# A change to a kernel

A Trainium2 kernel in raw Bass. Each change is traced through the code before it is run; then its result is given, and at the end why.

## The inputs

From the reference program:

~~~python
kernel_name = 'mk_gnn_preln_d4_gnn_r32_41ba97'
~~~

The reference program's inputs, by name, type and shape:

~~~text
x: float32 [3125, 128]
src: int32 [103125]
dst: int32 [103125]
edge_attr_64: float32 [103125, 64]
edge_type_100: int32 [103125]
L0_gnn_msg_w1: float32 [192, 128]
L0_gnn_msg_b1: float32 [128]
L0_gnn_msg_w2: float32 [128, 128]
L0_gnn_msg_b2: float32 [128]
L0_gnn_upd_w1: float32 [256, 128]
L0_gnn_upd_b1: float32 [128]
L0_gnn_upd_w2: float32 [128, 128]
L0_gnn_upd_b2: float32 [128]
L1_gnn_W: float32 [128, 128]
L1_gnn_attn: float32 [256]
L1_gnn_rel_emb: float32 [100, 1]
L2_gnn_W: float32 [128, 128]
L2_gnn_b: float32 [128]
L3_gnn_W_self: float32 [128, 128]
L3_gnn_b_self: float32 [128]
L3_gnn_W_neigh: float32 [128, 128]
L3_gnn_b_neigh: float32 [128]
~~~

## The kernel

This version passes the check below. Parts that the changes do not touch are left out, as marked.

~~~python
from contextlib import ExitStack
import concourse.bass as bass
from concourse import mybir
F32 = mybir.dt.float32
F16 = mybir.dt.float16
BF16 = mybir.dt.bfloat16
I32 = mybir.dt.int32
ALU = mybir.AluOpType
ACT = mybir.ActivationFunctionType
AX = mybir.AxisListType
ds = bass.ds
P = 128
D = 128
N = 3125
NT = -(-N // P)
# ... lines 16 to 18 left out
E = 103125
EC = -(-E // P)
ER = E - (P - 1) * EC
NREL = 100
BINS = NT * NT
ROW = D + 4
CH = 13
NCH = EC // CH
assert EC % (2 * CH) == 0
G = 4
RING = 8
BUFS = 4
SUMS = 4
LOOPS = ((E + BINS * P) // P + NT * (G - 1)) // G * G // (G * RING)
TT = LOOPS * RING * G
TCOL = -(-TT // P)
DUMMY = NT * P * NT
QP = 32
# ... lines 37 to 46 stand in the diff
BANK = 512
CUTS = [(a, min(a + BANK, NP)) for a in range(0, NP, BANK)]
INTERNAL = "Internal"
def back(i, k, n):
    return (i + (k - n) // RING if (k - n) // RING else i), (k - n) % RING
def loads(nc, engine, ap, top):
    return nc.values_load_multi_w_load_instructions(
        ap, engines=[engine], min_val=0, max_val=top,
        skip_runtime_bounds_check_because="the table counts bins: its values are in range by construction")[1]
class Chain:
    def __init__(self, eng, sem, count=None):
        self.eng, self.sem, self.value = eng, sem, [0] if count is None else count
    def __call__(self, ins):
        ins.then_inc(self.sem, 1)
        self.value[0] += 1
# ... lines 62 to 68 stand in the diff
    with ExitStack() as top:
        def tsb(name, shape, dt=F32):
            return top.enter_context(nc.sbuf_tensor(name, shape, dt))
        def sem(name):
            return top.enter_context(nc.semaphore(name))
# ... lines 74 to 88 left out
        S = tsb("S", [P, NT + 1, D + 1])
# ... lines 90 to 102 left out
        tmem = msb("tile_tables", [P, 3 * TT])
        tilei = tmem[0:1, :].bitcast(I32).rearrange("p (k t) -> p k t", k=3)
        keep = msb("keep", [P, TT])
# ... lines 106 to 110 left out
        with ExitStack() as srt:
            def sb(name, shape, dt=F32):
                return srt.enter_context(nc.sbuf_tensor(name, shape, dt))
# ... lines 114 to 124 left out
            zrow = sb("zrow", [P, BLK, ROW])
            s_cl = sem("padding_cleared")
            offs = sb("offs", [P, NT])
            incb = sb("incb", [P, BINS])
            kidx = sb("kidx", [P, 3, TCOL])
            cnt = sb("cnt", [NT, 8, NT])
# ... lines 131 to 145 stand in the diff
            s_st = sem("p_tables_stored")
            s_pn = sem("p_projected")
            s_pa = sem("p_parts_by_act")
            s_pp = sem("p_rests_by_dve")
            fullr = nc.dram_tensor("padding_tiles", [NT, WHOLE * (G - 1)], I32, kind=INTERNAL).ap()
            assert G == 4 and BINS % PADP == 0
            first_part, second_part, first_rest, third_part = ({} for _ in range(4))
            for n in range(NQ + 1):
# ... lines 154 to 162 stand in the diff
                NS = -(-EC // SUB)
                PW = P - 16
                def fb(name, shape, dt=F32):
                    return ctx.enter_context(nc.sbuf_tensor(name, shape, dt))
                raw = tmem[:, 0:3 * EC].bitcast(I32).rearrange("p (k c) -> p k c", k=3)
                hi = tmem[:, 3 * EC:5 * EC].bitcast(I32).rearrange("p (k c) -> p k c", k=2)
# ... lines 169 to 174 left out
                wraw = [fb("wraw%d" % k, [P, P]) for k in range(2)]
                wturn = fb("wturn", [P, 2, P])
                b2col = fb("b2col", [P, 1])
                at = fb("at", [P, 2])
                dcol = fb("dcol", [P, 3], I32)
                dcolf = fb("dcolf", [P, 3])
                iotam = fb("iotam", [P, 4, QP])
                iotaj = fb("iotaj", [P, 4, QP])
                sums25 = fb("sums25", [P, NT])
                same = fb("same", [P, P])
# ... lines 185 to 194 stand in the diff
                tp = ctx.enter_context(nc.psum_tensor("ln_tp0", [P, 2, BANK], F32))
                px = ctx.enter_context(nc.psum_tensor("pn_px", [P, 2, BANK], F32))
                wt = ctx.enter_context(nc.psum_tensor("w_tp", [P, 4, P], F32))
                s_ix = sem("p_indices")
                s_xl = sem("p_nodes")
                s_ld = sem("p_weights")
                s_pd = sem("p_padding")
                s_z = sem("p_zero_row")
# ... lines 203 to 207 left out
                s_dv = sem("p_counts_to_pe")
# ... lines 209 to 213 left out
                def _(sp):
                    sp.wait_ge(s_pd, 4)
                    for k, a in enumerate((src, dst, et)):
                        row = (1, 0, 2)[k]
                        av = a[0:(P - 1) * EC].rearrange("(p c) -> p c", c=EC)
                        sp.dma_start(raw[0:PW, row, :], av[0:PW, :]).then_inc(s_ix, 16)
                        sp.dma_start(raw[PW:P - 1, row, :], av[PW:P - 1, :]).then_inc(s_ix, 16)
                        sp.dma_start(raw[P - 1:P, row, 0:ER], a[(P - 1) * EC:E].rearrange("(p c) -> p c", p=1)).then_inc(s_ix, 16)
# ... lines 222 to 228 left out
                    sp.dma_start(c1col[:], c1.rearrange("(d a) -> d a", a=1)).then_inc(s_ld, 16)
                    sp.dma_start(b2col[:], b2.rearrange("(d a) -> d a", a=1)).then_inc(s_ld, 16)
                    sp.dma_start(c2bc[:], c2.partition_broadcast(P)).then_inc(s_ld, 16)
                    sp.dma_start(b1bc[:], b1.partition_broadcast(P)).then_inc(s_ld, 16)
# ... lines 233 to 243 stand in the diff
                    act.dma_start(X[:, 0:NT - 1, :], x[0:(NT - 1) * P, :].rearrange("(t p) d -> p t d", p=P)).then_inc(s_xl, 16)
                    act.dma_start(X[0:NR, NT - 1, :], x[(NT - 1) * P:N, :]).then_inc(s_xl, 16)
                    act.wait_ge(s_z, 2)
                    for k in range(1, BLK // ZR):
                        nc.scalar.activation(zrow[:, k * ZR:(k + 1) * ZR, :], zrow[:, 0:ZR, :], ACT.Copy)
# ... lines 249 to 273 left out
                    for k, name in enumerate(("WsT", "WnT")):
# ... lines 275 to 281 left out
                    act.dma_start(rowinc.rearrange("(a b) -> a b", a=NT), cnt[:, 6, :]).then_inc(s_st, 16)
                    act.wait_ge(s_dv, 4)
                    act.dma_start(padr.rearrange("k (s d) -> s k d", s=NT), pout[:]).then_inc(s_st, 16)
                    act.dma_start(fullr, fout[:]).then_inc(s_st, 16)
                @block.gpsimd
                def _(pool):
                    def line(out, pattern, base=0, step=0):
                        return nc.gpsimd.iota(out, pattern=pattern, base=base, channel_multiplier=step,
                                              allow_small_or_imprecise_dtypes=True)
                    nc.gpsimd.memset(zrow[:, 0:ZR, :], 0.0).then_inc(s_z, 1)
                    pool.wait_ge(s_z, 1)
                    nc.gpsimd.memset(zrow[:, 0:ZR, D:D + 2], -1.0).then_inc(s_z, 1)
                    line(dcol[:, 0:1], [[0, 1]], step=1)
                    line(iotam[:], [[0, 4], [1, QP]])
                    line(iotaj[:], [[1, 4], [0, QP]])
                    line(iota25[:], [[1, NT]])
                    line(rep32[:], [[1, QP], [0, SUB]])
                    line(rep25[:], [[1, NT], [0, SUB]])
                    nc.gpsimd.memset(ident[:], 0.0).then_inc(s_z, 1)
                    pool.wait_ge(s_z, 3)
                    nc.gpsimd.affine_select(out=ident[:], in_=ident[:], compare_op=ALU.not_equal, fill=1.0, base=0,
                                            pattern=[[-1, P]], channel_multiplier=1)
                    nc.gpsimd.memset(runs[:], 0.0).then_inc(s_con, 1)
                    line(iota32[:], [[1, QP]])
                    line(edges[:], [[NT, NT]], base=NT)
# ... lines 307 to 318 stand in the diff
                                            pattern=[[1, P]], channel_multiplier=-1)
                    nc.gpsimd.tensor_copy(identh[:], ident[:]).then_inc(s_con, 1)
                    nc.gpsimd.memset(PN[:, NT, :, :], 0.0)
                    pool.wait_ge(s_ld, 16 * 19)
                    nc.gpsimd.memset(relt[:, 0:1], 0.0)
                @block.vector
                def _(dve):
                    link = Chain(dve, s_ch)
                    lnk = Chain(dve, s_ln["chain"])
                    def onehots(n):
# ... lines 329 to 332 left out
                        nc.vector.tensor_tensor(ohs[:, n % 2, :, 0:w], rep32[:, :, 0:w],
                                                tile[:, 1, c].unsqueeze(1).to_broadcast([P, QP, w]), ALU.is_equal)
                        nc.vector.tensor_tensor(ohd[:, n % 2, :, 0:w], rep25[:, :, 0:w],
                                                tile[:, 0, c].unsqueeze(1).to_broadcast([P, NT, w]),
                                                ALU.is_equal).then_inc(s_oh, 1)
                    nc.vector.memset(X[:, NT - 1, :], 0.0).then_inc(s_pd, 1)
                    nc.vector.memset(w1bb[:], 0.0).then_inc(s_pd, 1)
                    nc.vector.memset(raw[:, 2, ER:EC], 0).then_inc(s_pd, 1)
                    nc.vector.memset(raw[:, 0:2, ER:EC], NP - 1).then_inc(s_pd, 1)
                    nc.vector.memset(eps[:], EPS)
                    link(nc.vector.memset(ones[:], 1.0))
                    dve.wait_ge(s_xl, 32)
# ... lines 345 to 350 left out
                    dve.wait_ge(s_ix, 16 * 9)
                    link(nc.vector.tensor_single_scalar(hi[:], raw[:, 0:2, :], 7, ALU.logical_shift_right))
# ... lines 353 to 360 left out
                    link(nc.vector.tensor_single_scalar(raw[:, 0:2, :], raw[:, 0:2, :], P - 1, ALU.bitwise_and))
# ... lines 362 to 365 left out
                    nc.vector.scalar_tensor_tensor(binf[:], tile[:, 1, :], float(NT), tile[:, 0, :], ALU.mult, ALU.add)
                    dve.wait_ge(s_con, 2)
                    nc.vector.tensor_single_scalar(dcol[:, 1:2], dcol[:, 0:1], QP - 1, ALU.bitwise_and)
                    link(nc.vector.tensor_single_scalar(dcol[:, 2:3], dcol[:, 0:1], 5, ALU.logical_shift_right))
                    link(nc.vector.tensor_copy(dcolf[:], dcol[:]))
                    nc.vector.tensor_scalar(sums25[:], iota25[:], dcolf[:, 1:2], None, ALU.is_equal)
                    link(nc.vector.tensor_scalar(same[:], iotam[:].rearrange("p a b -> p (a b)"), dcolf[:, 1:2], None, ALU.is_equal))
# ... lines 373 to 375 left out
                    for d in range(NT):
                        v = runs[:].rearrange("p h (q d) -> p d (h q)", d=NT)[:, d, :]
                        last = nc.vector.tensor_tensor_scan(v, ones[:, 0:1].to_broadcast([P, 4 * NCH]), v, 0.0, ALU.mult, ALU.add)
                    last.then_inc(s_dv, 1)
# ... lines 380 to 386 stand in the diff
                    link(nc.vector.tensor_scalar(cnt[:, 7, 2:3], cnt[:, 3, NT - 1:NT], float(G - 1), None, ALU.add))
                    link(nc.vector.tensor_copy(cnti[:, 0, 0:1], cnt[:, 7, 2:3]))
                    link(nc.vector.tensor_single_scalar(cnti[:, 1, 0:1], cnti[:, 0, 0:1], -G, ALU.bitwise_and))
                    nc.vector.tensor_copy(cnt[:, 7, 0:1], cnti[:, 1, 0:1]).then_inc(s_dv, 1)
                    dve.wait_ge(s_tp, 2)
                    link(nc.vector.tensor_copy(cnt[:, 7, 1:2], wt[0:NT, 2, NT:NT + 1]))
                    link(nc.vector.tensor_scalar(cnt[:, 6, :], cnt[:, 3, :], cnt[:, 7, 1:2], None, ALU.add))
                    link(nc.vector.tensor_tensor(cnt[:, 3, :], cnt[:, 6, :], cnt[:, 2, :], ALU.subtract))
# ... lines 395 to 419 stand in the diff
                    dve.wait_ge(s_tp, 3)
                    nc.vector.tensor_copy(offs[:], wt[:, 3, 0:NT])
                @block.tensor
                def _(pe):
# ... lines 424 to 451 left out
                    nc.tensor.matmul(px[0:NT, 0, 2 * P:3 * P], b2col[:].to_broadcast([P, NT]), wl["u1b"][:], start=True,
# ... lines 453 to 456 left out
                    nc.tensor.matmul(wt[0:NT, 2, NT:NT + 1], later[0:NT, 0:NT], cnt[:, 7, 0:1], start=True, stop=True).then_inc(s_tp, 1)
                    pe.wait_ge(s_dv, 3)
                    nc.tensor.matmul(wt[:, 3, 0:NT], before[:], runs[:, NCH - 1, 3 * NT:4 * NT], start=True, stop=False)
                    nc.tensor.matmul(wt[:, 3, 0:NT], same[0:NT, :], cnt[:, 4, :], start=False, stop=True).then_inc(s_tp, 1)
            with ExitStack() as ctx:
# ... lines 462 to 470 left out
                BODIES = NCH // 2
# ... lines 472 to 475 left out
                rows = sb2("rows", [P, 2, CH, ROW])
# ... lines 477 to 483 left out
                posi = sb2("posi", [P, 2, CH], I32)
# ... lines 485 to 496 left out
                junk4 = unused[:, CH * P:CH * P + 4 * BINS].rearrange("p (j b) -> p j b", j=4)
                o = (CH * P + 4 * BINS) // 2 + 2
# ... lines 499 to 525 left out
                tili = sb2("tili", [P, 4, TCOL], I32)
                tilk = sb2("tilk", [P, TCOL])
                junk = sb2("junk", [P, 2 * TCOL])
                s_tc = sem("s_tile_chain")
                s_ts = sem("s_tiles_ready")
# ... lines 531 to 541 left out
                def load(eng, i, b, h):
                    c0 = (i * 2 + h) * CH
                    eav = ea[0:(P - 1) * EC, :].rearrange("(p c) d -> p c d", c=EC)
                    eng.dma_start(ef[0:PW, b, h, :, :], eav[0:PW, ds(c0, CH), :]).then_inc(s_row[b][h], 16)
                    eng.dma_start(ef[PW:P - 1, b, h, :, :], eav[PW:P - 1, ds(c0, CH), :]).then_inc(s_row[b][h], 16)
                def load_last(eng, i, b, h, n):
                    c0 = (P - 1) * EC + (i * 2 + h) * CH
# ... lines 549 to 565 stand in the diff
                        for b in range(2):
                            for h in range(2):
# ... lines 568 to 573 stand in the diff
                            load(sp, i, i % 2, h)
                            n = min(CH, ER - (i * 2 + h) * CH)
                            if n > 0:
                                load_last(sp, i, i % 2, h, n)
                            else:
                                load_last(sp, 0, i % 2, h, 1)
                @block.scalar
                def _(act):
                    act.wait_ge(s_pad, 1)
                    def first(g):
                        k = min(4, NT - 4 * g)
                        act.wait_ge(s_pn, g + 1)
                        nc.scalar.activation(PN[:, 4 * g:4 * g + k, 0, :], pe_q[:, g % 2, 0:k * P].rearrange("p (t d) -> p t d", d=D),
# ... lines 587 to 602 left out
                    def indices(i, h, first):
# ... lines 604 to 607 left out
                        nc.scalar.activation(rows[:, h, :, D:D + 2].rearrange("p c k -> p k c"),
                                             lo[:, :, ds((i * 2 + h) * CH, CH)], ACT.Copy)
                        nc.scalar.activation(rows[:, h, :, D + 2:D + 3].squeeze(2), relc[:, h, :], ACT.Copy).then_inc(s_idx, 1)
                    def step(i, first, final):
# ... lines 612 to 625 left out
                    step(0, True, False)
                    with act.Fori(1, BODIES - 1) as i:
                        step(i, False, False)
                    act.wait_ge(s_ts, 1)
                    act.dma_start(tilef.rearrange("(p j) -> p j", j=TCOL), tilk[:]).then_inc(s_to, 16)
                    act.dma_start(tiler.rearrange("k (p j) -> p k j", j=TCOL), tili[:, 0:3, :]).then_inc(s_to, 16)
                    step(BODIES - 1, False, True)
                    act.wait_ge(s_to, 32)
                    act.wait_ge(s_te, BODIES * PAIRS)
                    act.wait_ge(s_pos, 2 * BODIES)
                    act.dma_start(keep[:], tilef[0:TT].partition_broadcast(P)).then_inc(s_tl, 16)
                    for k in range(3):
                        act.dma_start(tilei[:, k, :], tiler[k:k + 1, 0:TT]).then_inc(s_tl, 16)
                    projected(BODIES - 1, PAIRS - 1)
# ... lines 640 to 646 left out
                def _(dve):
                    def begin(i, h, first):
                        n = i * 2 + h
                        c = ds(n * CH, CH)
# ... lines 651 to 657 left out
                        nc.vector.tensor_tensor(ohF[:, h, :, :], iota32[:].unsqueeze(1).to_broadcast([P, CH, QP]),
                                                tile[:, 1, c].unsqueeze(2).to_broadcast([P, CH, QP]), ALU.is_equal)
                        nc.vector.tensor_tensor(ohD[:, h, :, :], iota25[:].unsqueeze(1).to_broadcast([P, CH, NT]),
                                                tile[:, 0, c].unsqueeze(2).to_broadcast([P, CH, NT]), ALU.is_equal)
                        nc.vector.tensor_copy(loc[:, h, :], lo[:, 0, c])
                        for j in range(4):
                            b = slice(QP * j, QP * j + QP)
                            last = nc.vector.tensor_tensor(base[b, h, :, j, :], runs[b, ds(n, 1), :].rearrange("p a (q d) -> p (a q) d", d=NT),
                                                           offs[b, :].unsqueeze(1).to_broadcast([QP, 4, NT]), ALU.add)
                        last.then_inc(s_hv, 1)
                        dve.wait_ge(s_hv, n + 1)
                        for c in range(CH):
                            last = nc.vector.scalar_tensor_tensor(junkW[:, c, :], iotar[:], typc[:, h, c:c + 1], relt[:],
                                                                  ALU.is_equal, ALU.mult, accum_out=relc[:, h, c:c + 1])
                            if c in LOW:
                                a, b = LOW[c]
                                nc.vector.tensor_tensor(ohL[:, h, a:b, :], iotah[:].unsqueeze(1).to_broadcast([P, b - a, P]),
                                                        loc[:, h, a:b].unsqueeze(2).to_broadcast([P, b - a, P]), ALU.is_equal)
# ... lines 676 to 682 left out
                    def places(i, h):
                        n = i * 2 + h
                        for c in range(CH):
                            if c % 4 == 0:
                                dve.wait_ge(s_br, n * 4 + c // 4 + 1)
                            last = nc.vector.scalar_tensor_tensor(junkR[:, c, :], br[:, c // 4 % 2, c % 4, :], binc[:, h, c:c + 1],
                                                                  later[:], ALU.is_equal, ALU.mult, accum_out=rank[:, h, c:c + 1])
# ... lines 690 to 698 left out
                        nc.vector.scalar_tensor_tensor(posf[:, h, :], look[:, h, :], -1.0, rank[:, h, :], ALU.add,
                                                       ALU.subtract).then_inc(s_lc, 1)
                    link_t = Chain(dve, s_tc)
                    def tables(part):
# ... lines 703 to 711 stand in the diff
                                k, j = n // TCOL, n % TCOL
                                ins = nc.vector.tensor_scalar(junk4[:, j % 4, :], incb[:], kidx[:, k, j:j + 1], None, ALU.is_le,
                                                              ALU.add, accum_out=table[:, k, j:j + 1])
                                if j % 4 == 3:
                                    link(ins)
                            return
                        nc.vector.tensor_tensor(tilk[:], table[:, 0, :], table[:, 1, :], ALU.is_equal)
                        link(nc.vector.tensor_tensor(table[:, 2, :], table[:, 2, :], table[:, 1, :], ALU.is_equal))
# ... lines 720 to 723 left out
                        link(nc.vector.scalar_tensor_tensor(table[:, 1, :], table[:, 3, :], -float(NT), table[:, 1, :],
# ... lines 725 to 727 left out
                        nc.vector.scalar_tensor_tensor(junk[:, 0:TCOL], table[:, 3, :], float(P * NT), table[:, 1, :],
                                                       ALU.mult, ALU.add)
                        link(nc.vector.tensor_copy(tili[:, 2, :], kidx[:, 1, :]))
                        link(nc.vector.tensor_single_scalar(tili[:, 3, :], tili[:, 2, :], SUMS * G - 1, ALU.bitwise_and))
                        link(nc.vector.tensor_copy(table[:, 0, :], tili[:, 3, :]))
                        link(nc.vector.tensor_scalar(table[:, 0, :], table[:, 0, :], float(DUMMY), None, ALU.add))
                        link(nc.vector.tensor_tensor(junk[:, TCOL:2 * TCOL], table[:, 0, :], junk[:, 0:TCOL], ALU.subtract))
                        link(nc.vector.tensor_tensor(junk[:, TCOL:2 * TCOL], junk[:, TCOL:2 * TCOL], table[:, 2, :], ALU.mult))
                        nc.vector.tensor_tensor(tili[:, 2, :], junk[:, 0:TCOL], junk[:, TCOL:2 * TCOL], ALU.add).then_inc(s_ts, 1)
# ... lines 737 to 759 left out
                    with dve.Fori(2 + PIECES, BODIES) as i:
# ... lines 761 to 766 left out
                    positions(BODIES - 1, 1, False)
                    def rest(g):
# ... lines 769 to 772 left out
                        nc.vector.tensor_tensor(pr[:, g % 2, 0:k, :], pe_q[:, g % 2, 0:k * P].rearrange("p (t d) -> p t d", d=D),
                                                PN[:, 4 * g:4 * g + k, 0, :], ALU.subtract).then_inc(s_pp, 1)
                    def third(g):
                        k = min(4, NT - 4 * g)
                        dve.wait_ge(s_pa, second_part[g])
                        nc.vector.tensor_tensor(PN[:, 4 * g:4 * g + k, 2, :], pr[:, g % 2, 0:k, :], PN[:, 4 * g:4 * g + k, 1, :],
                                                ALU.subtract).then_inc(s_pp, 1)
                    for g in range(NQ + 1):
# ... lines 781 to 784 left out
                        if g == 0:
                            nc.vector.tensor_tensor(X[:], X[:], c2bc[:].unsqueeze(1).to_broadcast([P, NT, D]), ALU.add)
                @block.tensor
                def _(pe):
# ... lines 789 to 797 left out
                    def bin_rows(i, h, g, first):
# ... lines 799 to 801 left out
                        for c in range(4 * g, min(4 * g + 4, CH)):
                            last = nc.tensor.matmul(br[:, g % 2, c % 4, :], binh[:, h, c:c + 1].to_broadcast([P, P]), identh[:],
                                                    start=True, stop=True)
                        last.then_inc(s_br, 1)
                    def lookups(i, h, part, first):
                        n = i * 2 + h
                        if part == 0:
# ... lines 809 to 815 left out
                        for q in PARTS[part]:
# ... lines 817 to 820 left out
                        if part == 2:
# ... lines 822 to 828 left out
                    def step(i, m, b, first, final):
                        for q in range(PAIRS):
# ... lines 831 to 839 left out
                            if not (final and h):
# ... lines 841 to 845 left out
                                if r == 5:
                                    for part in range(3):
                                        lookups(*to, part, False)
# ... lines 849 to 851 left out
                    for part in range(3):
                        lookups(0, 0, part, True)
                    assert BODIES % 2
                    step(0, 0, 0, True, False)
                    step(1, 0, 1, False, False)
                    with pe.Fori(1, BODIES // 2) as m:
                        for b in range(2):
                            step(m * 2 + b, m, b, False, False)
                    step(BODIES - 1, BODIES // 2, 0, False, True)
                    project(BODIES - 1, PAIRS - 1, False)
                    pe.wait_ge(s_cq, BODIES * PAIRS)
                    for g in range(NQ):
# ... lines 864 to 866 left out
                        nc.tensor.matmul(pe_q[:, g % 2, 0:k * D].rearrange("p (t d) -> p t d", d=D), ones[0:1, :],
                                         b1bc[0:1, :].unsqueeze(1).to_broadcast([1, k, D]), start=True, stop=False, skip_group_check=True)
                        for t in range(4 * g, 4 * g + k):
                            o = (t % 4) * P
                            last = nc.tensor.matmul(pe_q[:, g % 2, o:o + D], HT[:, t * P:(t + 1) * P], wl["w1a"][:], start=False,
                                                    stop=True, skip_group_check=True)
                        last.then_inc(s_pn, 1)
# ... lines 874 to 910 stand in the diff
                            if c in (0, 4, 8):
                                pool.wait_ge(s_cq, i * PAIRS + NEED[h][c // 4])
                                pool.sem_inc(s_go, 1)
                            pool.indirect_dma_start(
                                sortd, bass.IndirectOffsetOnAxis(ap=posi[:, h, c:c + 1], axis=0),
                                rows[:, h, c, :], None).then_inc(s_sc[h], 16)
                    for i in range(BODIES):
                        step(i)
                    pool.wait_ge(s_cl, 16 * PIECES_OF_PADDING)
                    for h in range(2):
                        pool.wait_ge(s_sc[h], 16 * CH * BODIES)
        with ExitStack() as ctx:
            def sb(name, shape, dt=F32):
                return ctx.enter_context(nc.sbuf_tensor(name, shape, dt))
# ... lines 925 to 929 left out
            rt = sb("rt", [P, RING, G, ROW])
# ... lines 931 to 965 left out
            sv = sortd.rearrange("(m j p) w -> m p j w", p=P, j=2 * G)
            GROUPS = LOOPS * RING
            def load(eng, m, r):
                eng.dma_start(rt[:, 2 * r:2 * r + 2, :, :].rearrange("p k j w -> p (k j) w"),
                              sv[ds(m, 1)].squeeze(0)).then_inc(s_rt[r], 16)
            def load_freed(eng, i, k, final):
                if k % 2 == 0 and not (final and k):
# ... lines 973 to 977 left out
                    if k:
                        load(eng, (i + 1) * (RING // 2) + k // 2 - 1, k // 2 - 1)
                    else:
                        load(eng, i * (RING // 2) + RING // 2 - 1, RING // 2 - 1)
            @block.sync
            def _(sp):
                def step(i, k):
                    n = i * RING + k
                    rows = loads(nc, mybir.EngineType.SP, tilei[0:1, 2, ds(n * G, G)], DUMMY + SUMS * G - 1)
                    for j in range(G):
                        sp.wait_ge(s_acc, n * G + j + 1)
                        sp.dma_start(ar[:, ds(rows[j], P, NT), :].rearrange("a p c -> p a c"),
                                     acc[:, k % SUMS, j, :].rearrange("p (a c) -> p a c", a=2)).then_inc(s_w[k % SUMS], 16)
                for r in range(RING // 2):
                    load(sp, r, r)
                with sp.Fori(0, LOOPS) as i:
                    for k in range(RING):
                        step(i, k)
# ... lines 996 to 998 left out
            def _(pool):
                def onehots(i, k, first):
# ... lines 1001 to 1005 left out
                    for j in range(G - 1):
                        last = nc.gpsimd.tensor_scalar(ohs[:, k % BUFS, j, :], iota128[:], rt[:, k, j, D + 1:D + 2], None, ALU.is_equal)
# ... lines 1008 to 1023 left out
                with pool.Fori(1, LOOPS - 1) as i:
# ... lines 1025 to 1033 left out
            def _(act):
# ... lines 1035 to 1045 left out
                def step(i, k, first, final):
# ... lines 1047 to 1064 left out
                for k in range(RING):
                    step(0, k, True, False)
                with act.Fori(1, LOOPS - 1) as i:
                    for k in range(RING):
                        step(i, k, False, False)
                for k in range(RING):
                    step(LOOPS - 1, k, False, True)
                negative(LOOPS - 1, RING - 1, False)
            @block.tensor
            def _(pe):
# ... lines 1075 to 1083 left out
                def tiles(hid_of, pair_of, first):
                    if hid_of:
                        ih, kh = hid_of
                        nh = ih * RING + kh
                        dt = loads(nc, mybir.EngineType.PE, tilei[0:1, 0, ds(nh * G, G)], NT)
# ... lines 1089 to 1097 left out
                    for j in range(G):
# ... lines 1099 to 1107 left out
                        if hid_of:
                            for part in range(3):
                                last = nc.tensor.matmul(px[:, kh % 2, j, :], dT[:, kh % 2, j, :],
                                                        PN[:, ds(dt[j], 1), part, :].squeeze(1), start=(part == 0), stop=(part == 2))
# ... lines 1112 to 1122 left out
                def step(i, k, first):
# ... lines 1124 to 1129 left out
                for k in range(RING):
                    step(0, k, True)
                with pe.Fori(1, LOOPS) as i:
                    for k in range(RING):
                        step(i, k, False)
# ... lines 1135 to 1139 left out
            def _(dve):
                nc.vector.tensor_copy(iota16[:], iota128[:].unsqueeze(2).to_broadcast([P, P, G]))
# ... lines 1142 to 1146 left out
                def onehots(i, k, first):
# ... lines 1148 to 1151 left out
                    nc.vector.tensor_tensor(ohd4[:, k % BUFS, :, :], iota16[:], low16[:, k, :].unsqueeze(1).to_broadcast([P, P, G]),
                                            ALU.is_equal).then_inc(s_od, 1)
# ... lines 1154 to 1159 left out
                def collect(i, k, first, j):
# ... lines 1161 to 1169 left out
                    nc.vector.scalar_tensor_tensor(acc[:, k % SUMS, j, :], before,
                                                   keep[:, at:at + 1] if isinstance(at, int) else keep[:, ds(at, 1)],
                                                   pm[:, j // 2, j % 2, :], ALU.mult, ALU.add).then_inc(s_acc, 1)
                def place(i, k):
                    return loads(nc, mybir.EngineType.DVE, tilei[0:1, 1, ds((i * RING + k) * G, 1)], NT)[0]
                def sums(i, k, first, st):
# ... lines 1176 to 1179 left out
                    Sv = S[:, ds(st, 1), :].squeeze(1)
                    nc.vector.tensor_tensor(Sv, Sv, ps[:, k % 2, 0:D + 1], ALU.add).then_inc(s_sa, 1)
                def source_onehot(i, k, first):
# ... lines 1183 to 1186 left out
                    nc.vector.tensor_scalar(ohs[:, k % BUFS, G - 1, :], iota128[:], rt[:, k, G - 1, D + 1:D + 2], None,
                                            ALU.is_equal).then_inc(s_o3, 1)
                def step(i, k, first, final):
# ... lines 1190 to 1213 left out
                for k in range(RING):
                    step(0, k, True, False)
                with dve.Fori(1, LOOPS - 1) as i:
                    for k in range(RING):
                        step(i, k, False, False)
                for k in range(RING):
                    step(LOOPS - 1, k, False, True)
# ... lines 1221 to 1229 left out
        assert HALF[0][1] * P % BANK == 0
        with ExitStack() as lay:
# ... lines 1232 to 1237 left out
            assert NT % R == 0
# ... lines 1239 to 1241 left out
            with ExitStack() as ctx:
                def sb(name, shape, dt=F32):
                    return ctx.enter_context(nc.sbuf_tensor(name, shape, dt))
# ... lines 1245 to 1260 left out
                s_tc = sem("u_sums_copied")
# ... lines 1262 to 1287 left out
                def _(pool):
                    pool.wait_ge(s_od, 2)
                    for c in range(NC):
                        t = tiles(c)
                        k = len(t)
                        nc.gpsimd.tensor_tensor(ODt[:, t[0]:t[0] + k, :], OD[:].unsqueeze(1).to_broadcast([NT, k, P]),
                                                ident[0:NT, t[0]:t[0] + k].unsqueeze(2).to_broadcast([NT, k, P]),
# ... lines 1295 to 1297 left out
                def _(pe):
                    def turn(c):
                        if c >= 2:
                            pe.wait_ge(s_tc, c - 1)
# ... lines 1302 to 1304 left out
                    def hidden(c):
# ... lines 1306 to 1309 left out
                        pe.wait_ge(s_tc, c + 1)
# ... lines 1311 to 1335 left out
                    nc.tensor.transpose(hp[0:NT, 0:P], S[:, 0:NT, D:D + 1].squeeze(2), ident[:]).then_inc(s_od, 1)
# ... lines 1337 to 1356 left out
                def _(act):
                    nc.scalar.activation(c02[:], c1col[:], ACT.Copy, scale=0.2).then_inc(s_c, 1)
                    act.wait_ge(s_c, 1)
                    def copy(c):
# ... lines 1361 to 1364 left out
                        nc.scalar.activation(ST[:, c % 2, 0:b - a], tp[:, c % 2, 0:b - a], ACT.Copy).then_inc(s_tc, 1)
                    def part(c):
# ... lines 1367 to 1386 left out
                    part(0)
                    for c in range(NC + 2):
                        if c + 2 < NC:
                            copy(c + 2)
                        if c + 1 < NC:
                            part(c + 1)
# ... lines 1393 to 1397 left out
                def _(dve):
# ... lines 1399 to 1454 left out
                    nc.vector.tensor_scalar(ss[:, 2, :], ss[:, 0, :], mn[:, 0:1], None, ALU.subtract)
            with ExitStack() as ctx:
# ... lines 1457 to 1465 left out
                def _(sp):
                    def load(s, r):
                        sp.dma_start(ab[:, r, :, :], arv[0, ds(s, 1), :, :, :].squeeze(0)).then_inc(s_ld[r], 16)
                    with sp.Fori(1, NT // R) as i:
                        for r in range(R):
                            sp.wait_ge(s_un, ((i - 1) * R + r) * 2 + 2)
                            load(i * R + r, r)
                @block.scalar
                def _(act):
                    def step(i, first):
                        for r in range(R):
                            s = i * R + r
                            act.wait_ge(s_ld[r], i * 16 + 16)
                            for h, (a, b) in enumerate(HALF):
# ... lines 1480 to 1482 left out
                                nc.scalar.activation(un[:, a:b, :], ab[:, r, a:b, :], ACT.Relu, bias=ss[:, 2, ds(s, 1)],
# ... lines 1484 to 1488 left out
                def _(dve):
                    def step(s, first):
                        for h, (a, b) in enumerate(HALF):
# ... lines 1492 to 1494 left out
                            nc.vector.scalar_tensor_tensor(MXv[:, a:b, :], un[:, a:b, :], ss[:, 2, ds(s, 1)], MXv[:, a:b, :],
                                                           ALU.subtract, ALU.min).then_inc(s_mx, 1)
# ... lines 1497 to 1502 left out
            with ExitStack() as ctx:
# ... lines 1504 to 1529 left out
                def _(dve):
# ... lines 1531 to 1541 left out
                    nc.vector.scalar_tensor_tensor(dm[:, NT:2 * NT], sd[:], 0.01, mc[:, 2, :], ALU.mult,
                                                   ALU.subtract).then_inc(s_m, 1)
# ... lines 1544 to 1556 left out
                def _(sp):
                    sp.dma_start(bbc[:], bb2.partition_broadcast(P)).then_inc(s_l, 16)
# ... lines 1559 to 1562 left out
                    sp.dma_start(RB[:].rearrange("p a n -> p (a n)"),
                                 nodes_row.rearrange("a n -> (a n)").partition_broadcast(P)).then_inc(s_b, 16)
                    sp.wait_ge(s_b, 32)
            with ExitStack() as ctx:
                def sb(name, shape, dt=F32):
                    return ctx.enter_context(nc.sbuf_tensor(name, shape, dt))
# ... lines 1569 to 1594 left out
                s_z = sem("w_zero")
# ... lines 1596 to 1670 left out
                def _(dve):
# ... lines 1672 to 1728 left out
                    nc.vector.memset(zb[:], 0.0).then_inc(s_z, 1)
# ... lines 1730 to 1758 left out
                def _(pe):
                    def clear(bank):
                        nc.tensor.matmul(num[:, bank, :], ones[0:1, :], zb[:], start=True, stop=False, skip_group_check=True)
# ... lines 1762 to 1809 left out
                    pe.wait_ge(s_z, 1)
# ... lines 1811 to 1901 left out
            def sb(name, shape, dt=F32):
                return ctx.enter_context(nc.sbuf_tensor(name, shape, dt))
# ... lines 1904 to 2028 left out
            def sb(name, shape, dt=F32):
                return ctx.enter_context(nc.sbuf_tensor(name, shape, dt))
# ... lines 2031 to 2130 left out
~~~

## The check

Each version is built for the chip and then run in the instruction-level simulator with its race detector on. The run must end, and the outputs must be finite and agree with the reference within bounds. A version can fail by a data race, a semaphore race, a deadlock, NaN or inf, wrong values, a read of memory that it has not written, or a refusal by the build. The simulator fills memory that was never written with NaN and refuses most reads of bytes that still belong to an earlier tile.

## Change 1, to the kernel above

~~~diff
--- before.py
+++ after.py
@@ -37,10 +37,8 @@
 ZR = 8
 BLK = 32
 WHOLE = P // BLK
-PARTS2 = (16, 8, 4, 2, 1)
-NPAD = WHOLE + len(PARTS2)
-EDGE = 1000
-FREE = 100
+NPAD = WHOLE
+LONG = 32
 PADP = 125
 BEYOND = 1048576.0
 EPS = 1e-5
@@ -62,7 +60,7 @@
         self.eng.wait_ge(self.sem, self.value[0])
 def build(nc, x, src, dst, ea, et, w1, b1, w2, b2, u1, c1, u2, c2,
           W1, attn, rel, W2, bb2, Ws, bs, Wn, bn, out):
-    sortd = nc.dram_tensor("sorted_rows", [TT * P, ROW], F32, kind=INTERNAL).ap()
+    sortd = nc.dram_tensor("sorted_rows", [(TT + LONG) * P, ROW], F32, kind=INTERNAL).ap()
     ar = nc.dram_tensor("count_matrices", [2, (NT + 1) * P * NT, P], F32, kind=INTERNAL).ap()
     rowinc = nc.dram_tensor("row_inc", [BINS], F32, kind=INTERNAL).ap()
     nodes_row = nc.dram_tensor("node_rows", [2, NP], F32, kind=INTERNAL).ap()
@@ -131,15 +129,16 @@
             pout = sb("pout", [NT, NPAD, NT], I32)
             fout = sb("fout", [NT, WHOLE * (G - 1)], I32)
             edges = sb("edges", [P, NT])
-            eight = sb("eight", [FREE, 2 * WHOLE])
             padi = sb("padi", [PADP, NPAD, BINS // PADP], I32)
             c2bc = sb("c2bc", [P, D])
             b1bc = sb("b1bc", [P, D])
             fulli = sb("fulli", [3 * NT, WHOLE], I32)
-            freei = sb("freei", [FREE, 2 * WHOLE], I32)
+            FREES = 2 * (ER // CH // 4 - 1)
+            assert FREES * LONG >= TT - E // P
+            freei = sb("freei", [1, FREES], I32)
+            strides = sb("strides", [1, FREES])
             s_zd = sem("rows_cleared")
             s_pi = sem("padding_in")
-            zv = sortd.rearrange("(n p k) w -> n p (k w)", p=P, k=ZR)
             tilef = nc.dram_tensor("tile_keeps", [TCOL * P], F32, kind=INTERNAL).ap()
             tiler = nc.dram_tensor("tile_rows", [3, TCOL * P], I32, kind=INTERNAL).ap()
             padr = nc.dram_tensor("padding_rows", [NPAD, BINS], I32, kind=INTERNAL).ap()
@@ -154,9 +153,6 @@
                 for k, (by_act, by_dve) in enumerate(((first_part, first_rest), (second_part, third_part))):
                     if 0 <= n - k < NQ:
                         by_act[n - k] = by_dve[n - k] = len(first_part) + len(second_part) + 1
-            BLIND = EDGE // ZR
-            assert EDGE - E // P <= FREE * 2 and EDGE % ZR == 0
-            CLEARED = 46
             with ExitStack() as ctx:
                 HS = 4
                 SUB = HS * CH
@@ -185,10 +181,8 @@
                 before = fb("before", [P, P])
                 cnti = fb("cnti", [NT, 2, NT], I32)
                 npad = fb("npad", [NT, NT], I32)
-                pmask = fb("pmask", [NT, 2 * len(PARTS2)], I32)
-                pbit = fb("pbit", [NT, 2 * len(PARTS2), NT], I32)
-                part = fb("part", [NT, len(PARTS2), NT])
                 pidx = fb("pidx", [NT, 2, NPAD, NT])
+                wholes = fb("wholes", [NT, 2, NT])
                 six = fb("six", [NT, WHOLE * (G - 1)])
                 fidx = fb("fidx", [NT, 3, WHOLE * (G - 1)])
                 hist = ctx.enter_context(nc.psum_tensor("hist", [P, 2, BANK], F32))
@@ -233,11 +227,6 @@
                     with nc.allow_non_contiguous_dma(reason="the attention vector as two columns"):
                         sp.dma_start(at[:], attn.rearrange("(a d) -> d a", a=2)).then_inc(s_ld, 16)
                     sp.dma_start(relt[:], rel.rearrange("r a -> a r").partition_broadcast(P).rearrange("p a r -> p (a r)")).then_inc(s_ld, 16)
-                    sp.wait_ge(s_z, 2)
-                    sp.wait_ge(s_xl, 32)
-                    sp.wait_ge(s_ix, 16 * 9)
-                    with sp.Fori(BLIND, BLIND + CLEARED) as n:
-                        sp.dma_start(zv[ds(n, 1)].squeeze(0), zrow[:, 0:ZR, :].rearrange("p k w -> p (k w)")).then_inc(s_zd, 16)
                 @block.scalar
                 def _(act):
                     act.wait_ge(s_pd, 1)
@@ -307,12 +296,9 @@
                     for k in range(3):
                         line(kidx[:, k, :], [[1, TCOL]], base=k - 1, step=TCOL)
                     line(six[:], [[1, WHOLE * (G - 1)]])
-                    line(eight[:], [[1, 2 * WHOLE]], step=2 * WHOLE)
+                    line(strides[:], [[LONG, FREES]])
                     line(iotar[:], [[1, NREL]])
                     line(iota128[:], [[1, P]])
-                    for k, size in enumerate(PARTS2):
-                        nc.gpsimd.memset(pmask[:, k:k + 1], size)
-                        nc.gpsimd.memset(pmask[:, len(PARTS2) + k:len(PARTS2) + k + 1], -size)
                     nc.gpsimd.memset(later[:], 1.0).then_inc(s_z, 1)
                     pool.wait_ge(s_z, 4)
                     nc.gpsimd.affine_select(out=later[:], in_=later[:], compare_op=ALU.is_gt, fill=0.0, base=0,
@@ -380,7 +366,9 @@
                     dve.wait_ge(s_tp, 1)
                     nc.vector.tensor_copy(cnt[:, 5, :], wt[0:NT, 2, 0:NT])
                     link(nc.vector.tensor_scalar(cnt[:, 2, :], wt[0:NT, 2, 0:NT], float(P - 1), float(P), ALU.add, ALU.max))
+                    nc.vector.tensor_copy(npad[:], cnt[:, 5, :])
                     link(nc.vector.tensor_copy(cnti[:, 0, :], cnt[:, 2, :]))
+                    nc.vector.tensor_single_scalar(npad[:], npad[:], 5, ALU.logical_shift_right)
                     link(nc.vector.tensor_single_scalar(cnti[:, 1, :], cnti[:, 0, :], 7, ALU.logical_shift_right))
                     link(nc.vector.tensor_copy(cnt[:, 2, :], cnti[:, 1, :]))
                     link(nc.vector.tensor_tensor_scan(cnt[:, 3, :], ones[0:NT, 0:NT], cnt[:, 2, :], 0.0, ALU.mult, ALU.add))
@@ -395,25 +383,16 @@
                     nc.vector.tensor_scalar(cnt[:, 4, :], cnt[:, 3, :], float(P), None, ALU.mult)
                     nc.vector.tensor_scalar(cnt[:, 0, :], cnt[:, 6, :], float(WHOLE), None, ALU.mult)
                     nc.vector.tensor_scalar(cnt[:, 7, 3:4], cnt[:, 6, NT - 1:NT], float(WHOLE), None, ALU.mult)
-                    link(nc.vector.scalar_tensor_tensor(npad[:], cnt[:, 2, :], float(P), cnt[:, 5, :], ALU.mult, ALU.subtract))
+                    nc.vector.tensor_copy(wholes[:, 0, :], npad[:])
                     nc.vector.tensor_tensor(cnt[:, 6, NT - 1:NT], cnt[:, 7, 0:1], cnt[:, 7, 1:2], ALU.add).then_inc(s_dv, 1)
                     dve.wait_ge(s_dv, 3)
-                    few = [NT, 2 * len(PARTS2), NT]
-                    link(nc.vector.tensor_tensor(pbit[:], npad[:].unsqueeze(1).to_broadcast(few),
-                                                 pmask[:].unsqueeze(2).to_broadcast(few), ALU.bitwise_and))
                     nc.vector.tensor_scalar(cnt[:, 7, 4:5], cnt[:, 6, NT - 1:NT], float(WHOLE), None, ALU.mult)
-                    for k in range(WHOLE):
-                        nc.vector.tensor_scalar(pidx[:, 0, k, :], cnt[:, 0, :], float(k + 1), None, ALU.subtract)
-                        nc.vector.tensor_scalar(pidx[:, 1, k, :], npad[:], float(BLK * (k + 1)), BEYOND, ALU.is_lt, ALU.mult)
-                    nc.vector.tensor_scalar(pidx[:, 1, WHOLE:NPAD, :], pbit[:, 0:len(PARTS2), :], 0.0, BEYOND, ALU.is_equal, ALU.mult)
-                    for k, size in enumerate(PARTS2):
-                        last = nc.vector.tensor_scalar(part[:, k, :], pbit[:, len(PARTS2) + k, :], 1.0 / size, None, ALU.mult)
+                    link(nc.vector.scalar_tensor_tensor(wholes[:, 1, :], cnt[:, 3, :], float(WHOLE), wholes[:, 0, :], ALU.mult, ALU.add))
+                    for k in range(NPAD):
+                        nc.vector.tensor_scalar(pidx[:, 0, k, :], wholes[:, 1, :], float(k), None, ALU.add)
+                        last = nc.vector.scalar_tensor_tensor(pidx[:, 1, k, :], wholes[:, 1, :], float(k), cnt[:, 0, :], ALU.add, ALU.is_ge)
                     link(last)
-                    for k, size in enumerate(PARTS2):
-                        last = nc.vector.scalar_tensor_tensor(pidx[:, 0, WHOLE + k, :], cnt[:, 0, :], float(BLK // size), part[:, k, :],
-                                                              ALU.mult, ALU.subtract)
-                    link(last)
-                    nc.vector.tensor_tensor(pout[:], pidx[:, 0, :, :], pidx[:, 1, :, :], ALU.add)
+                    nc.vector.scalar_tensor_tensor(pout[:], pidx[:, 1, :, :], BEYOND, pidx[:, 0, :, :], ALU.mult, ALU.add)
                     link(nc.vector.tensor_scalar(fidx[:, 0, :], six[:], cnt[:, 7, 3:4], None, ALU.add))
                     link(nc.vector.tensor_scalar(fidx[:, 1, :], fidx[:, 0, :], cnt[:, 7, 4:5], BEYOND, ALU.is_ge, ALU.mult))
                     nc.vector.tensor_tensor(fout[:], fidx[:, 0, :], fidx[:, 1, :], ALU.add).then_inc(s_dv, 1)
@@ -549,17 +528,22 @@
                     eng.dma_start(ef[P - 1:P, b, h, 0:n, :], ea[ds(c0, n), :].unsqueeze(0)).then_inc(s_row[b][h], 16)
                 @block.sync
                 def _(sp):
-                    for b in range(2):
-                        for h in range(2):
-                            load(sp, b, b, h)
-                            load_last(sp, b, b, h, CH)
-                    with sp.Fori(BLIND + CLEARED, TT // ZR) as n:
-                        sp.dma_start(zv[ds(n, 1)].squeeze(0), zrow[:, 0:ZR, :].rearrange("p k w -> p (k w)")).then_inc(s_zd, 16)
+                    load(sp, 0, 0, 0)
+                    load_last(sp, 0, 0, 0, CH)
                     sp.wait_ge(s_st, 48)
-                    sp.dma_start(incb[:], rowinc.partition_broadcast(P)).then_inc(s_pi, 16)
                     with nc.allow_non_contiguous_dma(reason="five bins in each partition"):
                         sp.dma_start(padi[:], padr.rearrange("k (p c) -> p k c", p=PADP)).then_inc(s_pi, 16)
                         sp.dma_start(fulli[:], fullr.rearrange("s (j c) -> (s j) c", c=WHOLE)).then_inc(s_pi, 16)
+                    sp.dma_start(incb[:], rowinc.partition_broadcast(P)).then_inc(s_pi, 16)
+                    for b in range(2):
+                        for h in range(2):
+                            if b or h:
+                                load(sp, b, b, h)
+                                load_last(sp, b, b, h, CH)
+                    def clear_free(c):
+                        first = loads(nc, mybir.EngineType.SP, freei[0:1, ds(c, 1)], TT)[0]
+                        sp.dma_start(sortd[ds(first * P, LONG * P), :].rearrange("(p k) w -> p (k w)", k=LONG),
+                                     zrow[:, 0:LONG, :].rearrange("p k w -> p (k w)")).then_inc(s_zd, 16)
                     whole = ER // CH // 2
                     even = whole // 2 * 2
                     with sp.Fori(1, even // 2) as m:
@@ -568,6 +552,11 @@
                                 sp.wait_ge(s_te, (m * 2 + b - 2) * PAIRS + (MEET + 1, PAIRS)[h])
                                 load(sp, m * 2 + b, b, h)
                                 load_last(sp, m * 2 + b, b, h, CH)
+                                if h == 0:
+                                    sp.wait_ge(s_tc, 1)
+                                    clear_free(m * 2 + b - 2)
+                                else:
+                                    sp.wait_ge(s_zd, (m * 2 + b - 1) * 16)
                     for i in range(even, BODIES):
                         for h in range(2):
                             sp.wait_ge(s_te, (i - 2) * PAIRS + (MEET + 1, PAIRS)[h])
@@ -703,9 +692,8 @@
                         link = link_t
                         if part == 0:
                             dve.wait_ge(s_pi, 48)
-                            nc.vector.scalar_tensor_tensor(freei[:], incb[0:FREE, BINS - 1:BINS].to_broadcast([FREE, 2 * WHOLE]),
-                                                           float(WHOLE), eight[:],
-                                                           ALU.mult, ALU.add)
+                            link(nc.vector.tensor_scalar(freei[:], strides[:], incb[0:1, BINS - 1:BINS], float(TT),
+                                                         ALU.add, ALU.min))
                         if part < PIECES - 1:
                             w = 3 * TCOL // (PIECES - 1)
                             for n in range(part * w, part * w + w):
@@ -874,37 +862,32 @@
                 @block.gpsimd
                 def _(pool):
                     nc.gpsimd.memset(rows[:, :, :, D + 3:D + 4], 0.0).then_inc(s_pad, 1)
-                    pool.wait_ge(s_zd, 16 * (TT // ZR - BLIND))
                     def clear(index, parts, size):
                         spots = sortd.rearrange("(n s) w -> n (s w)", s=size)
                         pool.indirect_dma_start(
                             spots, bass.IndirectOffsetOnAxis(ap=index, axis=0),
                             zrow[0:parts, 0:size, :].rearrange("p k w -> p (k w)"), None,
-                            bounds_check=EDGE * P // size - 1, oob_is_err=False).then_inc(s_cl, 16)
+                            bounds_check=TT * P // size - 1, oob_is_err=False).then_inc(s_cl, 16)
+                    COLS = BINS // PADP
+                    PIECES_OF_PADDING = NPAD * COLS + WHOLE
+                    AFTER = 4
+                    assert AFTER + PIECES_OF_PADDING - COLS < 2 * BODIES
                     def padding(n):
                         if n < NPAD * COLS:
-                            k, c = n // COLS, n % COLS
-                            clear(padi[:, k, c:c + 1], PADP, BLK if k < WHOLE else PARTS2[k - WHOLE])
-                        elif n < NPAD * COLS + WHOLE:
+                            clear(padi[:, n // COLS, n % COLS:n % COLS + 1], PADP, BLK)
+                        else:
                             c = n - NPAD * COLS
                             clear(fulli[:, c:c + 1], 3 * NT, BLK)
-                        else:
-                            c = n - NPAD * COLS - WHOLE
-                            clear(freei[:, c:c + 1], FREE, BLK)
-                    COLS = BINS // PADP
-                    PIECES_OF_PADDING = NPAD * COLS + 3 * WHOLE
-                    AFTER = 4
-                    assert AFTER + PIECES_OF_PADDING < 2 * BODIES
+                    pool.wait_ge(s_pi, 48)
+                    for n in range(COLS):
+                        padding(n)
+                    pool.wait_ge(s_cl, 16 * COLS)
                     def step(i):
                         for k in range(K):
                             h, c = k // CH, k % CH
                             if c == 0:
-                                n = i * 2 + h - AFTER
-                                if n == 0:
-                                    pool.wait_ge(s_pi, 48)
-                                if n == NPAD * COLS + WHOLE:
-                                    pool.wait_ge(s_ts, 1)
-                                if 0 <= n < PIECES_OF_PADDING:
+                                n = i * 2 + h - AFTER + COLS
+                                if COLS <= n < PIECES_OF_PADDING:
                                     padding(n)
                                 pool.wait_ge(s_idx, i * 2 + h + 1)
                                 pool.wait_ge(s_pos, i * 2 + h + 1)
~~~

### Trace

1. Hunks in order.
 - Constants: `PARTS2`, `EDGE` and `FREE` go; `NPAD = WHOLE` (4); `LONG = 32`.
 - `sortd` grows to `(TT + LONG) * P` rows.
 - `eight` goes; `freei` becomes `[1, FREES]` I32, `strides` is new, `zv` goes.
 - `BLIND` and `CLEARED` go.
 - `pmask`, `pbit` and `part` go; `wholes` is new.
 - The first block's SP loop of clears and its three waits go.
 - Pool: iota into `strides`, no `pmask` memsets.
 - DVE: `npad` is now the count shifted by 5; `pidx` and `pout` are rebuilt.
 - Second block SP: reordered loads, `clear_free`, new waits on `s_tc` and `s_zd`.
 - `tables(0)`: `freei` is linked on `s_tc`.
 - Pool: no wait on `s_zd`; the first `COLS` pieces are cleared before any scatter.

2. Constants. EC = 806, ER = 103125 - 127*806 = 763, NCH = 62, BODIES = 31. LOOPS: 183125//128 = 1430, plus 75 is 1505, rounded to 1504, over 32 is 47. TT = 1504, TCOL = 12. FREES = 2*(58//4 - 1) = 26. The assertion asks 832 >= 1504 - 805 = 699, which holds. COLS = 5, PIECES_OF_PADDING = 24, and 4 + 24 - 5 = 23 < 62. `sortd` has 1536 tiles; `sv` groups 8 tiles (192 groups) and `spots` groups 32 rows, both dividing evenly.

3. The count path on DVE. `tensor_copy(cnt[:, 5, :], ...)` is followed by a linked op, so cnt5 has landed when `npad` copies it. The `npad` copy is followed by the linked `cnti[:, 0, :]`, so the in-place shift by 5 reads landed data. The shift is followed by further links before `tensor_copy(wholes[:, 0, :], npad[:])`. That copy precedes the cnt6 write carrying `s_dv`, and `dve.wait_ge(s_dv, 3)` covers both on the FIFO engine. Then `wholes[:, 1]` = cnt3*4 + count//32, linked; cnt3 was linked too. No same-engine read is left without a wait.

4. Are the block indices right? For a bin starting at tile 10 with count 100: one tile, start block 40, end cnt0 = 44, wholes1 = 43. k=0 gives 43, inside; k=1 gives 44 >= 44, pushed out by BEYOND. Rows 96 to 127 are cleared, of which 96 to 99 are real. With count 0: one tile because of the max with 128, blocks 40 to 43 all cleared. With count 128: wholes1 = 44, nothing cleared, nothing needed. With count 129: two tiles, wholes1 = 44, blocks 44 to 47. At most four blocks ever remain, so NPAD = 4 suffices. cnt0 was taken from cnt6 before its last column is rounded, so the last bin's end is the unrounded one; `fout` covers the rounding tiles as it did. Values up to 1048576 + 6016 are exact in fp32, and outside `bounds_check` = 6015, so they are dropped.

5. Block k=0 overlaps real rows. Can its zeros land after a scatter? Pool waits `s_pi` 48, issues padding(0..4), all with k = 0, and then `pool.wait_ge(s_cl, 16 * COLS)` = 80 before `step(0)`. Only five clears have been issued, so 80 means all have landed. The scatters are issued later from the same sequencer, so they are ordered after. Blocks k >= 1 start at or above the count rounded up, so they hold no real row and may run beside scatters.

6. Are all later pieces issued? n = 2i + h + 1; n = 5 at i=2, h=0 and n = 23 at i=11, h=0. Pieces 5 to 19 are padi, 20 to 23 fulli. The end waits for 16*24 = 384, which equals the 24 increments.

7. Free tail. SP loop m = 1..13, b = 0..1: body index 2..27, c = 0..25, exactly the 26 columns of `freei`. first = min(total + 32c, 1504); the write ends at most at tile 1536, inside `sortd`. The total is at least 806, and 806 + 832 >= 1504, so every tile up to TT is covered. The total is `incb[0, BINS-1]`, the rounded end, so no used tile is touched. Shape: 4096 rows as 128 x (32*132) against `zrow[:, 0:32, :]` of BLK = 32; equal.

8. Clamped clears overlap: total 1100 gives c=12 the tiles 1484 to 1515, and c=13 the tiles 1504 to 1535. Are they ordered? At h=1, SP waits `s_zd` for (2m + b - 1)*16: c=0 gives 16, c=1 gives 32, c=25 gives 416. Each clear has landed before the next is issued, and the last before SP leaves the block. For what follows the block this also replaces Pool's removed wait; Pool's own clears and scatters in the block need none, since they touch no tile of the free tail.

9. Who writes `freei` and `strides`? Pool's iota fills `strides` in the first block, as it does `kidx`, read a block later. `freei` is the first link on `link_t` in `tables(0)`, after `s_pi` 48 brings `incb`; so `s_tc` >= 1 names it. The operand form, an fp32 pointer plus an immediate, also stands in the `fidx` line and is legal on VectorE. Other calls of `link_t` before `tables(0)` would lie in lines left out.

10. Does `sp.wait_ge(s_tc, 1)` close a cycle? SP blocks at body 2 after issuing both halves of bodies 0 and 1 and half (2,0). The DVE loop starting at `2 + PIECES` points to `tables(0)` around body 2, though its call is left out. Lookups for the next half are issued by PE at r == 5 of the present half, so positions up to (2,0) need PE only within body 1, and (2,1) only early in body 2, whose rows are loaded. Pool's early scatters need `s_pos`, `s_idx` and `s_cq` of those bodies. No SP load beyond (2,0) is asked for.

11. The new start of Pool waits `s_pi`. SP issues load(0,0,0), waits `s_st` 48 (three stores by ACT in the first block, the last two after `s_dv` 4) and issues three DMAs of 16. No circle.

12. The removed first-block waits on `s_z`, `s_xl` and `s_ix` guarded only the removed clears; ACT still waits `s_z` 2, DVE waits `s_xl` 32 and `s_ix` 144. `zrow` rows 8 to 31 come from ACT in the first block, as before. Pool's removed `s_ts` wait guarded `freei`, now read only by SP under `s_tc`.

13. Space shrinks: `pbit`, `part`, `pidx`, `pout` and `padi` lose far more than `strides`, `freei` and `wholes` add.

14. Weighing. No fault followed from the printed lines. The riskiest access is the k=0 clear over real rows, closed by `pool.wait_ge(s_cl, 16 * COLS)`; next is the dynamic tail clear, closed by the wait on `s_zd`. What remains is the unseen place of `tables(0)`. The forecast is that the version should pass.

Verdict before the run: it passes the check (chance of passing: 82 in 100).

### Result

The version failed with a data race.

~~~text
RaceCondition: Single-core race (core 0)
WRITE(cnt) without proper synchronization with prior op READ(cnt) which is DVE instruction #144, but this WRITE is only synchronized with DVE instructions through #142.
Prior Instruction I-415 : DVE TensorScalarPtr out=[dt.float32@cnt_set:[[200, 25], [1, 25]]] in=[dt.float32@cnt_set+150:[[200, 25], [1, 25]], 4] op0=AluOpType.mult reverse0=False op1=AluOpType.bypass reverse1=False apply_transpose=False is_tensor_scalar_addr=False is_scalar_tensor_tensor=False is_tensor_tensor_scan=False negate_second_output=False 
Current Instruction I-418 : DVE TensorTensor out=[dt.float32@cnt_set+174:[[200, 25], [1, 1]]] in=[dt.float32@cnt_set+175:[[200, 25], [1, 1]], dt.float32@cnt_set+176:[[200, 25], [1, 1]]] op=AluOpType.add  update:S[p_counts_to_pe]++1
~~~

## Trying a fix

I-415 is `nc.vector.tensor_scalar(cnt[:, 0, :], cnt[:, 6, :], float(WHOLE), None, ALU.mult)`: it reads row 6 of `cnt`, offsets 150 to 174, as DVE instruction #144. I-418 adds elements 175 and 176 and overwrites element 174, the last column of row 6. DVE had waited only through #142. Before the change, the linked `scalar_tensor_tensor` into `npad` stood between them, and its wait covered both readers of `cnt[:, 6, NT - 1]`, the `cnt[:, 7, 3:4]` line included. The change put the bare copy into `wholes[:, 0, :]` in its place and so lost that wait. The later `s_dv` wait comes after the write. A repair can restore a completion wait before the addition; linking the copy does so, since it follows both reads.

~~~diff
--- before.py
+++ after.py
@@ -384,5 +384,5 @@
                     nc.vector.tensor_scalar(cnt[:, 0, :], cnt[:, 6, :], float(WHOLE), None, ALU.mult)
                     nc.vector.tensor_scalar(cnt[:, 7, 3:4], cnt[:, 6, NT - 1:NT], float(WHOLE), None, ALU.mult)
-                    nc.vector.tensor_copy(wholes[:, 0, :], npad[:])
+                    link(nc.vector.tensor_copy(wholes[:, 0, :], npad[:]))
                     nc.vector.tensor_tensor(cnt[:, 6, NT - 1:NT], cnt[:, 7, 0:1], cnt[:, 7, 1:2], ALU.add).then_inc(s_dv, 1)
                     dve.wait_ge(s_dv, 3)
~~~

The linked copy increments `s_ch` and makes DVE wait for it, so both reads of row 6 are complete before element 174 is overwritten. `Chain` keeps its own count, the old code had a link at this place, and no space is added. The other new DVE sequences have links between dependent accesses. A second fault may still be hidden in the dynamic tail clears or in the unprinted place of `tables(0)`, but their printed waits appear sufficient. Chance of passing: 82 in 100.

The patched version passed the check.

The run confirms that the linked copy clears the reported race and that no further fault shows in the simulator; the patched version was not run on a chip. The patch cures the fault with the wait that stood here before the change. It keeps every part of the change. The printed DVE lines show no second place to mend.

## Why change 1 failed

The check asks that a DVE write be ordered by a wait or an explicit drain behind an earlier DVE instruction's read of the same bytes, even though both are on one engine: the message shows that rule by counting how far DVE was synchronized. What protected these lines before the change was the wait inside `Chain`, `self.eng.wait_ge(self.sem, self.value[0])`, run by the linked op on `npad`, although that op never touched row 6.

Harm on a chip is not settled. The Trainium skill's page "VectorE: DVE Perf Modes" measures stale reads after a write and finds one intervening op enough to remove them; here the order is a read and then a write, with two ops between I-415 and the overwrite.

The trace in hindsight. Step 3 failed in its last sentence, "No same-engine read is left without a wait." Its "`dve.wait_ge(s_dv, 3)` covers both on the FIFO engine" holds for the reads that come after that wait. It checked only that values had landed before being read; it never asked who still reads `cnt[:, 6, NT - 1:NT]` when it is overwritten.

Step 4 leaned on that same order, "cnt0 was taken from cnt6 before its last column is rounded", without a line that closes it.

The diff showed the fault: the minus line carries `link(`, the plus line in its place does not. Step 1 noted `npad` rebuilt but not the lost wait. Step 14's "No fault followed from the printed lines" was therefore false, and it ranked the wrong access as riskiest.

To carry over. When a change removes a linked instruction or replaces it by an unlinked one, list every earlier unwaited read and write on that engine, including those of buffers the instruction never touched. Check that no such read meets a later overwrite, and no such write a later read or overwrite, before a wait that covers it.
